# A change to a kernel

A Trainium2 kernel in raw Bass. Each change is traced through the code before it is run; then its result is given, and at the end why.

## The inputs

From the reference program:

~~~python
kernel_name = 'mk_xattn_ffn_d1_seqx_r8_0ee34e'
~~~

The reference program's inputs, by name, type and shape:

~~~text
x: float32 [16, 256, 128]
ctx_1024: float32 [16, 64, 128]
mask_1x1xSxS2_if1: int32 [1, 1, 256, 64]
L0_xattn_Wq: float32 [128, 128]
L0_xattn_Wk: float32 [128, 128]
L0_xattn_Wv: float32 [128, 128]
L0_xattn_Wo: float32 [128, 128]
L0_ffn_centroids: float32 [8, 128]
L0_ffn_routing_bias: float32 [8]
L0_ffn_Wfc_r: float32 [8, 512, 128]
L0_ffn_Wproj_r: float32 [8, 128, 512]
L0_ffn_Wfc_sh: float32 [2, 512, 128]
L0_ffn_Wproj_sh: float32 [2, 128, 512]
~~~

## The kernel

This version passes the check below. Parts that the changes do not touch are left out, as marked.

~~~python
import numpy as np
from contextlib import ExitStack
import concourse.bass as bass
from concourse import mybir
F32 = mybir.dt.float32
F16 = mybir.dt.float16
I32 = mybir.dt.int32
BF16 = mybir.dt.bfloat16
ALU = mybir.AluOpType
ACT = mybir.ActivationFunctionType
AX_X = mybir.AxisListType.X
AX_XY = mybir.AxisListType.XY
P = 128
D = 128
B, S, SK = 16, 256, 64
H, DK = 16, 8
HH = H // 2
PAIRS = B // 2
TILES = B * S // P
TP = TILES // PAIRS
# ... lines 21 to 30 left out
ROW = 2 * D + 2
NG = 8
ROUNDS, REST = divmod(MAX_TILES, NG)
QUAD = 4
GRP = 32
NGRP = P // GRP
# ... lines 37 to 48 stand in the diff
def xattn_moe_kernel(nc, x, ctx_t, wq_t, wk_t, wv_t, wo_t, cent_t, rbias, wfc_t, wproj_t, out, gathered, results):
    with ExitStack() as stack:
        def sb(name, shape, dt=F32):
            return stack.enter_context(nc.sbuf_tensor(name, shape, dt))
        def sem(name):
            return stack.enter_context(nc.semaphore(name))
# ... lines 55 to 57 left out
        centH = sb("centH", [P, EXPERTS], F16)
        centL = sb("centL", [P, EXPERTS], F16)
        bias8 = sb("bias8", [P, EXPERTS])
        ident = sb("ident", [P, P])
        negI = sb("negI", [P, P], BF16)
        eps = sb("eps", [P, 1])
        zero = sb("zero", [P, 1])
# ... lines 65 to 71 stand in the diff
        mv = sb("mv", [P, TILES, 2])
        sd = sb("sd", [P, TILES])
        rstd = sb("rstd", [P, TILES])
        shift = sb("shift", [P, TILES])
# ... lines 76 to 84 left out
        xs = sb("xs", [P, TILES, ROW], F16)
# ... lines 86 to 88 left out
        E = sb("E", [P, 4, HH, P, 2])
        oT = sb("oT", [P, 2, 2, P])
        x2 = sb("x2", [P, 2, TILES * P], F16)
        wfcH = sb("wfcH", [P, NE, F], F16)
        wfcL = sb("wfcL", [P, NE, F], F16)
        wprojH = sb("wprojH", [P, NE, FC * D], F16)
        wprojL = sb("wprojL", [P, NE, FC * D], F16)
        gate = sb("gate", [P, 2, TILES])
        ident16 = sb("ident16", [P, P], F16)
        before = sb("before", [P, P], BF16)
        ones16 = sb("ones16", [P, P], BF16)
        member = sb("member", [P, EXPERTS, TILES], BF16)
        newrow = sb("newrow", [P, EXPERTS, TILES])
        region = sb("region", [P, EXPERTS, TILES])
        tile_no = sb("tile_no", [P, MAX_TILES, EXPERTS])
        slot = sb("slot", [P, 2, TILES], I32)
        token = sb("token", [P, 2, TILES], I32)
# ... lines 106 to 113 stand in the diff
        xnT = x2_rest[:, B * SK:B * SK + 2 * TP * P].rearrange("p (j t) -> p j t", j=2)
        q_flat = qRep[:].rearrange("p a g q -> p (a g q)")
        xg = q_flat[:, 0:NG * 2 * ROW].rearrange("p (k s r) -> p k s r", k=NG, s=2)
        xgT = q_flat[:, NG * 2 * ROW:NG * 2 * ROW + 4 * GT].rearrange("p (k l q) -> p k l q", k=2, l=2)
# ... lines 118 to 120 left out
        NR = 12
        rt = E_flat[:, 0:NR * TILES * EXPERTS].rearrange("p (n t e) -> p n t e", n=NR, t=TILES)
        hid = sb("hid", [P, FC, BANK])
# ... lines 124 to 130 stand in the diff
        wq, wk, wv = (xs_flat[:, 4 * D + 2 * D * i:6 * D + 2 * D * i].bitcast(F32)
                      for i in range(3))
        row_of = [q_flat[:, a * HH * S:(a + 1) * HH * S] for a in range(PAIRS)]
# ... lines 134 to 137 left out
        select = row_of[5][:, 0:2 * QUARTER * P].rearrange("p (l g m) -> p l g m", l=2, g=QUARTER)
# ... lines 139 to 142 left out
                 x2_flat[:, 0:4 * 2 * F].bitcast(F32).rearrange("p (e n) -> p e n", n=F)]
        high_w, low_w = ([w[:, lo:hi] for w, (lo, hi) in zip(ws, WEIGHT_PARTS)] for ws in (
            (wfcH, wfcH, wfcH, wprojH, wprojH), (wfcL, wfcL, wfcL, wprojL, wprojL)))
# ... lines 146 to 157 stand in the diff
        t2_ps = banks[:, 6:8, :]
        r_ps = banks[:, 6, :]
        rank_ps, tot_ps = (banks[:, 6, i * 256:i * 256 + 256].rearrange("p (e t) -> p e t", e=EXPERTS)
                           for i in (0, 1))
        up_ps = [banks[:, i, :] for i in (0, 1, 2, 3)]
        dn_ps = [banks[:, i, :] for i in (4, 5)]
        g_ps = [banks[:, i, 0:BANK // 2].bitcast(F16).rearrange("p (l q) -> p l q", l=2) for i in (6, 7)]
        ctx_loaded, wq_loaded, wo_loaded = sem("ctx_loaded"), sem("wq_loaded"), sem("wo_loaded")
        x_loaded = [sem(f"x_loaded{q}") for q in range(4)]
        weights_loaded, small_loaded = [sem(f"weights_loaded{i}") for i in range(5)], sem("small_loaded")
        masks = sem("masks")
        k_ready, v_ready = sem("k_ready"), sem("v_ready")
        khi_ready, klo_ready, V_ready = sem("khi_ready"), sem("klo_ready"), sem("V_ready")
        select_ready, wqP_ready, inv_step = sem("select_ready"), sem("wqP_ready"), sem("inv_step")
        spread, spread_out = ([sem(f"{n}{i}") for i in range(2)] for n in ("spread", "spread_out"))
        q_stored = [sem(f"q_stored{j}") for j in range(2)]
        q_loaded = [sem(f"q_loaded{a}") for a in range(PAIRS)]
        qhi_ready, qlo_ready = sem("qhi_ready"), sem("qlo_ready")
        high_ready, low_ready = ([sem(f"{n}_ready{i}") for i in range(5)] for n in ("high", "low"))
        weight_scaled, raw_scaled = sem("weight_scaled"), [sem(f"raw_scaled{i}") for i in (3, 4)]
        ln_step = sem("ln_step")
# ... lines 179 to 185 stand in the diff
        o_ready, oT_ready, y_ready, x_added = (sem(n) for n in ("o_ready", "oT_ready", "y_ready", "x_added"))
        xn2_ready, x2_added, t2_ready, hi_ready, lo_ready, x2_ready = (
            sem(n) for n in ("xn2_ready", "x2_added", "t2_ready", "hi_ready", "lo_ready", "x2_ready"))
        ln2_step, seed_ready, newton_step, rstd2_ready = (
            sem(n) for n in ("ln2_step", "seed_ready", "newton_step", "rstd2_ready"))
        route_ready, rstep, rneed, rexp = (sem(n) for n in ("route_ready", "rstep", "rneed", "rexp"))
        up_ready, h_ready, dn_ready, acc_done = (
            sem(n) for n in ("up_ready", "h_ready", "dn_ready", "acc_done"))
        late_ready, late_added = sem("late_ready"), sem("late_added")
        h32_ready, hlo_ready, gh32_ready, ghlo_ready = (
            sem(n) for n in ("h32_ready", "hlo_ready", "gh32_ready", "ghlo_ready"))
        member_ready, rank_ready, slot_ready, token2_ready, table_ready = (
            sem(n) for n in ("member_ready", "rank_ready", "slot_ready", "token2_ready", "table_ready"))
        scattered = [sem(f"scattered{i}") for i in range(2)]
        padding_ready, padded = sem("padding_ready"), sem("padded")
        xg_loaded = [sem(f"xg_loaded{i}") for i in range(NG)]
        gT_ready, xgT_ready, gup_ready, gh_ready, gdn_ready, yg_ready = (
            sem(n) for n in ("gT_ready", "xgT_ready", "gup_ready", "gh_ready", "gdn_ready", "yg_ready"))
        yg_stored = [sem(f"yg_stored{i}") for i in range(NG)]
        yk_loaded = [sem(f"yk_loaded{i}") for i in range(PAIRS)]
        own_waits = sem("own_waits")
        gate_ready, gated = sem("gate_ready"), sem("gated")
        combined, combined_half = sem("combined"), sem("combined_half")
        stored = sem("stored")
        block = stack.enter_context(nc.Block())
        @block.sync
        def _(sp):
            sp.dma_start(ctxT, ctx_t).then_inc(ctx_loaded, 16)
            sp.dma_start(wk, wk_t).then_inc(ctx_loaded, 16)
            sp.dma_start(wv, wv_t).then_inc(ctx_loaded, 16)
            xv = x.rearrange("(q t p c) d -> q p t (c d)", q=4, p=P, c=2)
            Xv = X[:].rearrange("p (q a) b c d -> p q (a b) (c d)", q=4)
            for q in range(4):
                sp.dma_start(Xv[:, q], xv[q]).then_inc(x_loaded[q], 16)
                if q == 0:
                    sp.dma_start(wq, wq_t).then_inc(wq_loaded, 16)
            def load_weights(i):
                lo, hi = WEIGHT_PARTS[i]
                sp.dma_start(raw_w[i], (wfc_t, wproj_t)[i // 3][:, lo:hi]).then_inc(weights_loaded[i], 16)
# ... lines 225 to 228 left out
            sp.wait_ge(masks, BASICS)
            for b in range(2):
                for half in range(2):
# ... lines 232 to 244 stand in the diff
            def load_q(n, j):
                pair = 2 * n + j
                sp.wait_ge(q_stored[j], 16 * n + 16)
                if pair == 6:
# ... lines 249 to 285 stand in the diff
                n = sp.value_load(counts[0:1, e:e + 1], min_val=0, max_val=B * S) if e < EXPERTS else 0
                rows = gathered[bass.ds(n + e * REGION, GT)]
                sp.dma_start(rows.rearrange("(s p) r -> p s r", p=P), padding).then_inc(padded, 16)
            sp.wait_ge(padded, 16 * (EXPERTS + 1))
            for portion, (lo, hi) in enumerate(PORTIONS):
                sp.wait_ge(scattered[portion], 16 * 2 * (hi - lo))
            def load_tile(j, k, n):
                if n is not None:
                    sp.wait_ge(yg_stored[k], 32 * n)
                    sp.sem_inc(own_waits, 1)
                row = sp.value_load(table[0:1, 1, bass.ds(j, 1)], min_val=0, max_val=EXPERTS * REGION)
                sp.dma_start(xg[:, k], gathered[bass.ds(row, GT)].rearrange("(s p) r -> p s r", p=P)
# ... lines 298 to 300 left out
            with sp.Fori(1, ROUNDS) as n:
# ... lines 302 to 305 left out
            for k in range(NG):
                sp.wait_ge(yg_stored[k], 32 * (ROUNDS + (k < REST)))
            rv = results.rearrange("(a p n) d -> a p (n d)", a=PAIRS, p=P)
            for a in range(PAIRS):
                sp.dma_start(yk[:, a].rearrange("p k t d -> p (k t d)"), rv[a]).then_inc(yk_loaded[a], 16)
            for a in range(PAIRS):
                sp.wait_ge(combined, a + 1)
                sp.dma_start(ov[:, a], Xo[:, a]).then_inc(stored, 16)
            sp.wait_ge(stored, 16 * PAIRS)
        @block.gpsimd
        def _(pool):
            g = nc.gpsimd
            built = [0]
            def then(ins):
                built[0] += 1
                ins.then_inc(masks, 1)
                pool.wait_ge(masks, built[0])
# ... lines 323 to 326 left out
            then(g.memset(zero[:], 0.0))
            then(g.memset(wo[:], 0.0))
            then(g.memset(negI[:], 0.0))
# ... lines 330 to 336 stand in the diff
                then(g.memset(vPad[j][:], 0.0))
            then(g.memset(consts[:, 2], W_SCALE))
            then(g.iota(iota8[:], [[-1, EXPERTS]], base=EXPERTS, channel_multiplier=0,
# ... lines 340 to 348 left out
            then(g.iota(region[:], [[REGION, EXPERTS], [0, TILES]], base=0, channel_multiplier=0,
# ... lines 350 to 354 left out
            assert built[0] == BUILT, built
# ... lines 356 to 373 left out
            def normalise(k, u):
                pool.wait_ge(rz_ready, u + 1)
                for half in range(2):
                    heads = E[:, k, half * HH // 2:half * HH // 2 + HH // 2]
                    g.tensor_tensor(heads, heads, rZ[:, k % 2, :].unsqueeze(1).unsqueeze(3).broadcast_to([P, HH // 2, P, 2]),
# ... lines 379 to 419 left out
            pool.wait_ge(raw_ready, UNITS)
            g.memset(padding, 0.0).then_inc(padding_ready, 1)
            pool.wait_ge(padding_ready, 1)
            g.iota(padding[:, :, 2 * D:ROW].bitcast(I32), [[0, 2], [0, 1]], base=SKIP, channel_multiplier=0
                   ).then_inc(padding_ready, 1)
            for portion, (lo, hi) in enumerate(PORTIONS):
                for k in range(2):
# ... lines 427 to 434 left out
                    for i in range(lo, hi):
# ... lines 436 to 439 left out
            def results_out(i, k):
                pool.wait_ge(yg_ready, i + 1)
                pool.sem_inc(own_waits, 1)
                for h in range(2):
                    g.indirect_dma_start(
                        out=results,
                        out_offset=bass.IndirectOffsetOnAxis(ap=xg[:, k, h, 2 * D:ROW].bitcast(I32), axis=0),
# ... lines 447 to 454 left out
        def _(act):
            s = nc.scalar
            act.wait_ge(masks, BASICS)
            s.activation(tables[:, 0:1], eps[:], ACT.Sqrt, bias=eps[:])
            for half in range(2):
                act.wait_ge(k_ready, half + 1)
                s.activation(ks[:, 0, half], k_ps[half], ACT.Copy).then_inc(khi_ready, 1)
            def deviation(q):
                tiles = slice(2 * TP * q, 2 * TP * q + 2 * TP)
                act.wait_ge(mv_ready, q + 1)
                s.activation(sd[:, tiles], mv[:, tiles, 1], ACT.Sqrt, bias=eps[:]).then_inc(sd_ready, 1)
            def highs(part, lo, hi):
                if part == 0:
                    act.wait_ge(weights_loaded[0], 16)
                for e in range(lo, hi):
                    if part:
                        act.wait_ge(weight_scaled, WEIGHT_PARTS[part][0] + e + 1 - WEIGHT_PARTS[1][0])
                    s.activation(high_w[part][:, e], raw_w[part][:, e], ACT.Copy, scale=1.0 if part else W_SCALE
                                 ).then_inc(high_ready[part], 1)
            def high_and_scaled(part, e):
# ... lines 475 to 477 left out
                s.activation(high_w[part][:, e], w, ACT.Copy, scale=W_SCALE).then_inc(high_ready[part], 1)
                s.activation(w, w, ACT.Copy, scale=W_SCALE).then_inc(raw_scaled[part - 3], 1)
            def spread_k_out(half):
                act.wait_ge(spread[0], half + 1)
                s.activation(kRep[:, :, half * QUARTER:half * QUARTER + 2].rearrange("p a g s -> p g a s"),
                             spread_ps[half][0].rearrange("p g (a s) -> p g a s", s=SK), ACT.Copy).then_inc(spread_out[0], 1)
            def first_norm(pair):
                act.wait_ge(rstd_ready, pair // 2 + 1)
                if pair > 1:
                    act.wait_ge(t_ready, pair - 1)
                j = pair % 2
                for i in range(TP):
                    at = slice(pair * TP + i, pair * TP + i + 1)
                    last = s.activation(xn[:, j, i], X[:, pair, i // 2, i % 2, :], ACT.Identity,
                                        bias=shift[:, at], scale=rstd[:, at])
                last.then_inc((xn_ready, xn1_ready)[j], 1)
            def copy_xnT(pair):
                act.wait_ge(t_ready, pair + 1)
                s.activation(xnT[:, pair % 2], t_in[pair], ACT.Copy).then_inc(xnT_ready, 1)
            def high_q(pair):
                act.wait_ge(q_ready, pair + 1)
                if pair > 1:
                    act.wait_ge(q_stored[pair % 2], 16 * (pair // 2))
                s.activation(qs[:, pair % 2, 0], q_in[pair], ACT.Copy).then_inc(qhi_ready, 1)
            def spread_v(j, pair):
                for b in range(2):
                    r = slice(64 * b, 64 * b + 64)
                    dst = vPad[j][r].rearrange("p a (h s) -> p a h s", s=GRP + DK)[:, :, :, 2 * DK * b:2 * DK * b + DK]
                    src = V[r, pair, :].rearrange("p (a h d) -> p a h d", a=2, d=DK)
                    last = s.activation(dst, src, ACT.Copy)
                last.then_inc(vPad_ready, 1)
            spread_k_out(0)
            deviation(0)
            first_norm(1)
            spread_k_out(1)
            for pair in range(2):
                copy_xnT(pair)
# ... lines 515 to 560 stand in the diff
                act.wait_ge(o_ready, u + 1)
                s.activation(oT[:, k % 2], o_ps[:, 0:2 * P], ACT.Copy).then_inc(oT_ready, 1)
            def exps(u, k, again):
                if again:
                    act.wait_ge(o_ready, u - 3)
                for i in range(2):
                    act.wait_ge(s_ready, 2 * u + i + 1)
                    s.activation(E[:, k, 4 * i:4 * i + 4].rearrange("p g q o -> p g o q"),
                                 scores[:, 2 * i:2 * i + 2].rearrange("p b (g o q) -> p (b g) o q", o=2, q=P), ACT.Exp,
                                 scale=DK ** -0.5).then_inc(exp_done, 1)
            def second_norm(n, j, again):
                pair = 2 * n + j
                act.wait_ge(rstd2_ready, n + 1)
                if again:
                    act.wait_ge(lo_ready, pair - 1)
                for i in range(TP):
                    at = slice(j * TP + i, j * TP + i + 1)
                    last = s.activation(xn[:, j, i], X[:, pair, i // 2, i % 2, :], ACT.Identity,
                                        bias=shift2[:, at], scale=rstd2[:, at])
                last.then_inc(xn2_ready, 1)
                act.wait_ge(xn2_ready, pair + 1)
                s.activation(xs[:, bass.ds(pair * TP, TP), 0:D], xn[:, j], ACT.Copy).then_inc(hi_ready, 1)
            def add_norm(n, j):
                pair = 2 * n + j
                act.wait_ge(xn2_ready, pair + 1)
                for i in range(TP):
                    xv = X[:, pair, i // 2, i % 2, :]
                    at = slice(j * TP + i, j * TP + i + 1)
                    last = s.activation(xv, xv, ACT.Identity, bias=shift2[:, at], scale=rstd2p1[:, at])
                last.then_inc(x2_added, 1)
            def copy_x2(pair):
                act.wait_ge(t2_ready, pair + 1)
                s.activation(x2[:, :, bass.ds(pair * BANK, BANK)], t2_ps, ACT.Copy).then_inc(x2_ready, 1)
            def four_units(n, first=False, second=False, third=False, last=False):
                for k in range(4):
# ... lines 596 to 603 left out
                    if first or second:
                        prologue_rest(u)
                    if k == 0 and not (first or second):
                        second_norm(n - 2, 1, not third)
                    if k == 1 and not first:
                        spread_v(1, 2 * n + 1)
                    if k in (1, 2) and not (first or second):
# ... lines 611 to 614 left out
                    if k == 3 and not last:
                        spread_v(0, 2 * n + 2)
                if second:
                    act.wait_ge(low_ready[3], 6)
                if not first:
                    second_norm(n - 1, 0, not second)
            four_units(0, first=True)
            four_units(1, second=True)
# ... lines 623 to 636 left out
            def sigmoid_exps(portion):
                lo, hi = PORTIONS[portion]
                act.wait_ge(rneed, 2 * portion + 2)
                s.activation(rt[:, 1:3, lo:hi], rt[:, 1:3, lo:hi], ACT.Exp, scale=-1.0).then_inc(rexp, 1)
# ... lines 641 to 658 left out
            s.activation(r1[:, 4:6], r1[:, 4:6], ACT.Exp).then_inc(rexp, 1)
# ... lines 660 to 690 left out
        def _(dve):
            v = nc.vector
            v.memset(select, 0.0).then_inc(select_ready, 1)
            dve.wait_ge(select_ready, 1)
# ... lines 695 to 703 stand in the diff
                own = range(8 * q, 8 * q + 8)
                for i in own:
                    last = v.bn_stats(stats1[:, i, :], X[:, i // 4, i // 2 % 2, i % 2, :])
# ... lines 707 to 711 left out
            def inverse(i):
                tiles = slice(2 * TP * i, 2 * TP * i + 2 * TP)
                dve.wait_ge(sd_ready, i + 1)
                v.reciprocal(rstd[:, tiles], sd[:, tiles]).then_inc(inv_step, 1)
                dve.wait_ge(inv_step, i + 1)
                v.scalar_tensor_tensor(shift[:, tiles], mv[:, tiles, 0], -1.0, rstd[:, tiles], ALU.mult, ALU.mult
                                       ).then_inc(rstd_ready, 1)
            def first_norm():
                for i in range(TP):
                    last = v.tensor_scalar(xn[:, 0, i], X[:, 0, i // 2, i % 2, :], mv[:, i:i + 1, 0],
                                           rstd[:, i:i + 1], ALU.subtract, ALU.mult)
                last.then_inc(xn_ready, 1)
            def lows(part, lo, hi):
                for e in range(lo, hi):
# ... lines 726 to 728 left out
            def low_q(pair):
                dve.wait_ge(qhi_ready, pair + 1)
                v.tensor_tensor(qs[:, pair % 2, 1], q_in[pair], qs[:, pair % 2, 0], ALU.subtract).then_inc(qlo_ready, 1)
# ... lines 732 to 734 left out
            def spread_k_out(half):
                dve.wait_ge(spread[1], half + 1)
                v.tensor_copy(kRep[:, :, half * QUARTER + 2:half * QUARTER + 4].rearrange("p a g s -> p g a s"),
                              spread_ps[half][1].rearrange("p g (a s) -> p g a s", s=SK)).then_inc(spread_out[1], 1)
# ... lines 739 to 741 left out
            inverse(0)
            first_norm()
            dve.wait_ge(wq_loaded, 16)
            v.tensor_copy(wqP.rearrange("p (h x g) -> p h x g", h=2, g=QUARTER),
                          wq.rearrange("p (h g x) -> p h x g", h=2, g=QUARTER)).then_inc(wqP_ready, 1)
            for half in range(2):
                spread_k_out(half)
            for pair in range(2):
                low_q(pair)
            first_stats(1)
# ... lines 752 to 761 stand in the diff
                dve.wait_ge(x_added, 4 * n + 2 * j + 2)
                for i in own:
                    last = v.bn_stats(stats[:, i, :], X[:, 2 * n + j, i // 2 % 2, i % 2, :])
# ... lines 765 to 781 left out
            def max_heads(u, k):
                dve.wait_ge(raw_ready, u + 1)
                v.tensor_reduce(Mx[:, k % 2, :], scores.rearrange("p b (h q) -> p q (b h)", q=P),
                                AX_X, ALU.max).then_inc(max_ready, 1)
            def sum_heads(u, k):
                dve.wait_ge(exp_done, 2 * u + 2)
# ... lines 788 to 799 left out
                v.tensor_tensor(centL[:], cent[:], centH[:], ALU.subtract).then_inc(rstep, 1)
            def four_units(n, first, second):
                for k in range(4):
# ... lines 803 to 808 stand in the diff
                    if k == 3 and not first:
                        deviation_seed(n - 1, not second)
                    if not (first and k == 0):
# ... lines 812 to 819 stand in the diff
                        pair_stats(n - 1, k - 1)
            four_units(0, True, False)
            four_units(1, False, True)
# ... lines 823 to 826 left out
            def late_low(pair, j):
                tiles = slice(pair * TP, pair * TP + TP)
# ... lines 829 to 851 left out
            def then(ins):
                steps[0] += 1
                ins.then_inc(rstep, 1)
                dve.wait_ge(rstep, steps[0])
            cum, tot = (rt[:, i].rearrange("p t e -> p (t e)").rearrange("p (e t) -> p e t", e=EXPERTS)
                        for i in (10, 11))
            def scores_in(portion):
                lo, hi = PORTIONS[portion]
                t, tok8 = slice(lo, hi), [P, hi - lo, EXPERTS]
                dve.wait_ge(route_ready, portion + 1)
                raw = r_ps[:, 0:(hi - lo) * EXPERTS].rearrange("p (t e) -> p t e", e=EXPERTS)
# ... lines 863 to 866 left out
            def choose(portion, i=None):
                def low(c):
                    if i is not None:
                        low_hidden(i, c)
                lo, hi = PORTIONS[portion]
                t, tok8 = slice(lo, hi), [P, hi - lo, EXPERTS]
                def all8(x):
                    return x.unsqueeze(2).broadcast_to(tok8)
                def pick(scores_, slot, k):
                    then(v.tensor_reduce(r1[:, k, t], scores_, AX_X, ALU.max))
                    then(v.tensor_tensor(rt[:, slot, t], scores_, all8(r1[:, k, t]), ALU.is_equal))
                    then(v.tensor_tensor(rt[:, slot, t], rt[:, slot, t], iota8[:].unsqueeze(1).broadcast_to(tok8),
                                         ALU.mult))
                    then(v.tensor_reduce(r1[:, k + 1, t], rt[:, slot, t], AX_X, ALU.max))
                    then(v.tensor_tensor(rt[:, slot + 1, t], rt[:, slot, t], all8(r1[:, k + 1, t]), ALU.is_equal))
# ... lines 882 to 885 left out
                low(0)
                then(v.scalar_tensor_tensor(rt[:, 7, t], rt[:, 6, t], -4.0, rt[:, 4, t], ALU.mult, ALU.add))
                pick(rt[:, 7, t], 8, 2)
                low(1)
                v.tensor_tensor(member[:, :, t].rearrange("p e t -> p t e"), rt[:, 6, t], rt[:, 9, t], ALU.add
                                ).then_inc(member_ready, 1)
                low(2)
                low(3)
            def place(portion, i):
                lo, hi = PORTIONS[portion]
                t = slice(lo, hi)
                dve.wait_ge(rank_ready, portion + 1)
                then(v.tensor_copy(tot[:, :, t], tot_ps[:, :, 0:hi - lo]))
# ... lines 899 to 901 left out
                if hi == TILES:
                    then(v.tensor_copy(counts[:], cum[:, :, TILES - 1]))
                c = cum[:, :, t]
                then(v.tensor_tensor(c, c, tot[:, :, t], ALU.subtract))
                then(v.tensor_tensor(c, c, rank_ps[:, :, 0:hi - lo], ALU.add))
                then(v.tensor_tensor(c, c, region[:, :, t], ALU.add))
                low_hidden(i, 0)
                for k, hot in enumerate((6, 9)):
                    then(v.tensor_tensor(rt[:, 5, t], rt[:, hot, t], c.rearrange("p e t -> p t e"), ALU.mult))
                    then(v.tensor_reduce(r1[:, 9, t], rt[:, 5, t], AX_X, ALU.add))
                    then(v.tensor_copy(slot[:, k, t], r1[:, 9, t]))
                    low_hidden(i, k + 1)
                v.tensor_copy(xs[:, t, 2 * D:ROW].bitcast(I32), token[:, 0, t].unsqueeze(2)).then_inc(slot_ready, 1)
# ... lines 915 to 920 left out
            def second_rows(portion):
                lo, hi = PORTIONS[portion]
                dve.wait_ge(scattered[portion], 16 * (hi - lo))
                v.tensor_copy(xs[:, lo:hi, 2 * D:ROW].bitcast(I32), token[:, 1, lo:hi].unsqueeze(2)
# ... lines 925 to 951 left out
            for j in range(2):
                pair = PAIRS - 2 + j
                for i in range(TP):
                    at = j * TP + i
                    last = v.tensor_scalar(xn[:, j, i], X[:, pair, i // 2, i % 2, :], mv2[:, at, 0:1],
                                           y[:, at:at + 1], ALU.subtract, ALU.mult)
# ... lines 958 to 971 left out
            then(v.tensor_copy(r1[:, 9, 0:EXPERTS], counts[:]))
            nt, end = r1[:, 10, 0:EXPERTS], r1[:, 11, 0:EXPERTS]
            then(v.tensor_scalar(tiles_of[:], r1[:, 9, 0:EXPERTS], float(GT - 1), None, ALU.add))
# ... lines 975 to 990 left out
            for n, hot in enumerate((6, 9)):
                then(v.tensor_tensor(rt[:, 5], rt[:, hot], rt[:, 3], ALU.mult))
                then(v.tensor_reduce(r1[:, 4 + n], rt[:, 5], AX_X, ALU.add))
# ... lines 994 to 1004 left out
            then(v.tensor_tensor(r1[:, 6], r1[:, 4], r1[:, 5], ALU.max))
            v.tensor_tensor(r1[:, 4], r1[:, 4], r1[:, 6], ALU.subtract).then_inc(rneed, 1)
            v.tensor_tensor(r1[:, 5], r1[:, 5], r1[:, 6], ALU.subtract).then_inc(rneed, 1)
# ... lines 1008 to 1013 left out
            then(v.tensor_tensor(r1[:, 7], r1[:, 4], r1[:, 5], ALU.add))
            then(v.reciprocal(r1[:, 8], r1[:, 7]))
            for n in range(2):
                v.tensor_tensor(gate[:, n], r1[:, 4 + n], r1[:, 8], ALU.mult).then_inc(gate_ready, 1)
# ... lines 1018 to 1064 left out
        def _(pe):
# ... lines 1066 to 1072 left out
            def spread_k(half):
                pe.wait_ge(klo_ready, half + 1)
                for side in range(2):
                    if half and side:
                        pe.wait_ge(spread_out[0], 1)
                    for g in range(2):
                        o = spread_ps[half][side][:, g, :]
                        t.matmul(o, select[:, 0, 2 * side + g], ks[:, 0, half], start=True, stop=False)
                        last = t.matmul(o, select[:, 1, 2 * side + g], ks[:, 1, half], start=False, stop=True)
                    last.then_inc(spread[side], 1)
            pe.wait_ge(select_ready, 2)
# ... lines 1084 to 1090 stand in the diff
                                        start=True, stop=True)
                    last.then_inc(v_ready, 1)
            pe.wait_ge(masks, BASICS)
# ... lines 1094 to 1113 stand in the diff
                        last = t.matmul(q_in[pair][64 * b:64 * b + 64, S * half:S * half + S],
                                        wqP[:, 64 * half:64 * half + 64], xnT[:, pair % 2, S * b:S * b + S],
                                        start=True, stop=True)
                last.then_inc(q_ready, 1)
            for pair in range(2):
                transposes(pair)
# ... lines 1120 to 1145 stand in the diff
                for i in range(4):
                    last = t.matmul(scores[:, i, :], negI[:], Mx[:, k % 2, :].unsqueeze(1).broadcast_to([P, 4, P]),
                                    start=False, stop=True, skip_group_check=True)
                    if i % 2:
                        last.then_inc(s_ready, 1)
            def weighted_values(u, k, half):
                pe.wait_ge(attn_ready, 2 * u + half + 1)
                for odd in range(2):
                    for j in range(NGRP):
                        at = 2 * j * (GRP + DK) + odd * GRP
                        last = t.matmul(o_ps[GRP * j:GRP * j + GRP, P * half:P * half + P],
                                        vPad[k // 2][:, half, at:at + GRP], E[:, k, half * HH // 2 + j, :, odd],
                                        start=(odd == 0), stop=(odd == 1))
                if half:
                    last.then_inc(o_ready, 1)
            def project_out(u, k, first):
# ... lines 1162 to 1165 left out
                    for half in range(2):
                        last = t.matmul(y_ps[:, D * b:D * b + D], oT[:, k % 2, half], wo[:, b, half],
                                        start=(half == 0), stop=(half == 1))
# ... lines 1169 to 1183 stand in the diff
                        project_out(u - 3, (k - 3) % 4, first and k == 3)
                    values = not (first and k < 2)
                    if values:
                        if k % 2 == 0:
                            pe.wait_ge(vPad_ready, 2 * n + k // 2)
# ... lines 1189 to 1196 left out
                    if n == 2 and k == 1:
                        pe.wait_ge(qlo_ready, PAIRS)
# ... lines 1199 to 1216 left out
            pe.wait_ge(vPad_ready, PAIRS)
# ... lines 1218 to 1221 left out
            for part, (lo, hi) in enumerate(WEIGHT_PARTS):
                pe.wait_ge(low_ready[part], hi - lo)
            def route(portion):
                lo, hi = PORTIONS[portion]
                pe.wait_ge(x2_ready, hi // TP)
                for i in range(lo, hi):
                    tok = slice(P * i, P * i + P)
                    o = r_ps[:, EXPERTS * (i - lo):EXPERTS * (i - lo) + EXPERTS]
# ... lines 1230 to 1233 left out
            def ranks(portion):
                lo, hi = PORTIONS[portion]
                pe.wait_ge(member_ready, portion + 1)
                t.matmul(rank_ps[:, :, 0:hi - lo], before[:], member[:, :, lo:hi], start=True, stop=True)
                t.matmul(tot_ps[:, :, 0:hi - lo], ones16[:], member[:, :, lo:hi], start=True, stop=True
                         ).then_inc(rank_ready, 1)
            def shared_up(pair, e, i, c, first=False):
                if not first:
                    pe.wait_ge(h_ready, i * FC + c - 3)
                f = slice(c * P, c * P + P)
# ... lines 1244 to 1247 left out
            def shared_expert(pair, j, e, i, dn_reused=True, first=False, last=False):
                for c in range(FC):
# ... lines 1250 to 1256 left out
                    for q in range(TP):
                        o, tok, f = dn_ps[j][:, P * q:P * q + P], slice(P * q, P * q + P), slice(c * D, c * D + D)
                        t.matmul(o, hidH[:, e, c, tok], wprojL[:, e, f], start=(e == 0 and c == 0 and q == 0),
                                 stop=False, skip_group_check=True)
                        t.matmul(o, hidH[:, e, c, tok], wprojH[:, e, f], start=False, stop=False,
                                 skip_group_check=True)
                        last_product = t.matmul(o, hidL[:, e, c, tok], wprojH[:, e, f], start=False,
                                                stop=(e == 1 and c == FC - 1), skip_group_check=True)
# ... lines 1265 to 1272 left out
            pe.wait_ge(exp_done, 2 * UNITS)
# ... lines 1274 to 1325 left out
            def routed_down(i, k, e, first):
# ... lines 1327 to 1330 left out
                for h in range(2):
                    for c in range(FC):
                        o, tok, f = dn_ps[j][:, P * h:P * h + P], slice(P * h, P * h + P), bass.ds(c * D, D)
# ... lines 1334 to 1400 left out
~~~

## The check

Each version is built for the chip and then run in the instruction-level simulator with its race detector on. The run must end, and the outputs must be finite and agree with the reference within bounds. A version can fail by a data race, a semaphore race, a deadlock, NaN or inf, wrong values, a read of memory that it has not written, or a refusal by the build. The simulator fills memory that was never written with NaN and refuses most reads of bytes that still belong to an earlier tile.

## Change 1, to the kernel above

~~~diff
--- before.py
+++ after.py
@@ -37,12 +37,10 @@
 LATE = PAIRS // 2
 PORTIONS = ((0, TILES - 2 * TP), (TILES - 2 * TP, TILES))
 WEIGHT_PARTS = ((0, 4), (4, 6), (6, NE), (0, 6), (6, NE))
-LOW_UNITS = (3, 5, 6, 7)
 WEIGHT_UNITS = ((), ((3, 0),), ((3, 1),), ((3, 2),), ((3, 3),), ((3, 4), (3, 5)), ((4, 0), (4, 1)), ((4, 2), (4, 3)))
 LN2_STEPS = 5
 QUARTER = 4
-BASICS, BUILT = 6, 23
-PAD_PARTS = 4 * QUARTER
+BASICS, BUILT = 6, 22
 SKIP = 1 << 20
 NBANK = 8
 BANK = 512
@@ -65,7 +63,7 @@
         tables = sb("tables", [P, 2])
         V = sb("V", [P, PAIRS, D])
         kRep = sb("kRep", [P, PAIRS, HH, SK], F16)
-        kPad = sb("kPad", [P, 2, 2, HH, 2, SK], F16)
+        spare = sb("spare", [P, 2 * ROW + 2 * 12 * TILES], F16)
         vPad = [sb(f"vPad{j}", [P, 2, HH * (GRP + DK)]) for j in range(2)]
         qRep = sb("qRep", [P, PAIRS, HH, S], F16)
         xn = sb("xn", [P, 2, TP, D])
@@ -106,8 +104,7 @@
         counts = sb("counts", [P, EXPERTS], I32)
         tiles_of = sb("tiles_of", [P, EXPERTS], I32)
         table = sb("table", [P, 2, -(-MAX_TILES // QUAD) * QUAD], I32)
-        kPad_flat = kPad[:].rearrange("p j o g b s -> p (j o g b s)")
-        padding = kPad_flat[:, 0:2 * ROW].rearrange("p (s r) -> p s r", s=2)
+        padding = spare[:, 0:2 * ROW].rearrange("p (s r) -> p s r", s=2)
         x2_flat = x2[:].rearrange("p l t -> p (l t)")
         x2_rest = x2_flat[:, B * S:].bitcast(F32)
         ctxT = x2_rest[:, 0:B * SK].rearrange("p (a b s) -> p a b s", a=PAIRS, b=2)
@@ -124,7 +121,7 @@
         q_rows = nc.dram_tensor("q_rows", (PAIRS, 2, P, 2 * S), F16, kind="Internal").ap()
         hidH, hidL = (E_flat[:, 4096 + 2048 * l:6144 + 2048 * l].bitcast(F16).rearrange(
             "p (j c n) -> p j c n", j=2, c=FC) for l in (0, 1))
-        r1 = kPad_flat[:, 2 * ROW:2 * ROW + 2 * 12 * TILES].bitcast(F32).rearrange("p (n t) -> p n t", n=12)
+        r1 = spare[:, 2 * ROW:2 * ROW + 2 * 12 * TILES].bitcast(F32).rearrange("p (n t) -> p n t", n=12)
         stats1 = Z[:].rearrange("p k q -> p (k q)")[:, 0:TILES * 6].rearrange("p (t s) -> p t s", s=6)
         xs_flat = xs[:].rearrange("p t r -> p (t r)")
         wqP = xs_flat[:, 0:2 * D].bitcast(F32)
@@ -146,12 +143,12 @@
         iota8 = sb("iota8", [P, EXPERTS])
         banks = stack.enter_context(nc.psum_tensor("banks", [P, NBANK, BANK], F32))
         k_ps = [banks[:, i, :] for i in (0, 1)]
-        v_ps = [banks[:, i, :] for i in (4, 5)]
+        v_ps = [banks[:, i, :] for i in (0, 1)]
         spread_ps = [[banks[:, 2 * i:2 * i + 2, :] for i in sides] for sides in ((1, 3), (0, 1))]
         t_ps = [banks[:, i, :] for i in (4, 5)]
         q_ps = [banks[:, i, :] for i in (6, 7)]
-        t_in = [t_ps[0], t_ps[1], t_ps[0], t_ps[1]] + 4 * [banks[:, 6, :]]
-        q_in = [q_ps[0], q_ps[1], q_ps[0], q_ps[1]] + 4 * [banks[:, 7, :]]
+        t_in = t_ps + (PAIRS - 2) * [banks[:, 6, :]]
+        q_in = q_ps + (PAIRS - 2) * [banks[:, 7, :]]
         scores = banks[:, 0:4, :]
         o_ps = banks[:, 4, :]
         y_ps = banks[:, 5, :]
@@ -179,7 +176,7 @@
         mv_ready, sd_ready, rstd_ready = sem("mv_ready"), sem("sd_ready"), sem("rstd_ready")
         xn_ready, xn1_ready, t_ready, xnT_ready, q_ready = (
             sem(n) for n in ("xn_ready", "xn1_ready", "t_ready", "xnT_ready", "q_ready"))
-        kPad_loaded, vPad_ready = [sem(f"kPad_loaded{j}") for j in range(2)], sem("vPad_ready")
+        vPad_ready = sem("vPad_ready")
         raw_ready, max_ready, s_ready = sem("raw_ready"), sem("max_ready"), sem("s_ready")
         exp_done, z_ready, rz_ready, attn_ready = (
             sem(n) for n in ("exp_done", "z_ready", "rz_ready", "attn_ready"))
@@ -232,13 +229,6 @@
                     for j in range(NGRP):
                         sp.dma_start(wo[GRP * j + 2 * DK * b:GRP * j + 2 * DK * (b + 1), b, half, :],
                                      wo_t[64 * half + 2 * DK * j:64 * half + 2 * DK * (j + 1), :]).then_inc(wo_loaded, 16)
-            def pad_k(pair, lo=0, hi=PAD_PARTS):
-                j = pair % 2
-                if pair > 1:
-                    sp.wait_ge(raw_ready, 2 * pair - 2)
-                for i in range(lo, hi):
-                    r = slice(DK * i, DK * i + DK)
-                    sp.dma_start(kPad[r, j, i % 2, :, i // 2 % 2], kRep[r, pair]).then_inc(kPad_loaded[j], 16)
             def store_q(n, j):
                 sp.wait_ge(qlo_ready, 2 * n + j + 1)
                 sp.dma_start(q_rows[2 * n + j].rearrange("l p n -> p l n"), qs[:, j]).then_inc(q_stored[j], 16)
@@ -249,37 +239,23 @@
                     sp.wait_ge(low_ready[1], 2)
                 if pair == 7:
                     sp.wait_ge(q_stored[0], 16 * n + 16)
-                src = q_rows[pair].rearrange("l (r g) n -> (l r) (g n)", g=QUARTER)
-                for i in range(2):
-                    sp.dma_start(qRep[64 * i:64 * i + 64, pair].rearrange("p g q -> p (g q)"), src
-                                 ).then_inc(q_loaded[pair], 16)
+                for l in range(2):
+                    src = q_rows[pair, l].rearrange("(r g) n -> r (g n)", g=QUARTER)
+                    for i in range(2):
+                        sp.dma_start(qRep[2 * i + l:P:4, pair].rearrange("p g q -> p (g q)"), src
+                                     ).then_inc(q_loaded[pair], 16)
             sp.dma_start(cent[:], cent_t).then_inc(small_loaded, 16)
             sp.dma_start(bias8[:], rbias).then_inc(small_loaded, 16)
-            sp.wait_ge(masks, BASICS + 2)
-            for side in range(2):
-                sp.wait_ge(spread_out[side], 2)
-            pad_k(0, 0, 4)
-            store_q(0, 0)
-            pad_k(0, 4, 6)
-            store_q(0, 1)
-            pad_k(0, 6, 9)
-            load_q(0, 0)
-            pad_k(0, 9)
-            load_q(0, 1)
+            for j in range(2):
+                store_q(0, j)
+            for j in range(2):
+                load_q(0, j)
             for part in range(3, 5):
                 load_weights(part)
-            pad_k(1)
-            for j in range(2):
-                store_q(1, j)
-            for j in range(2):
-                load_q(1, j)
-            for n in range(2, PAIRS // 2):
+            for n in range(1, PAIRS // 2):
                 for j in range(2):
-                    pad_k(2 * n + j - 2)
                     store_q(n, j)
                     load_q(n, j)
-            for pair in range(PAIRS - 2, PAIRS):
-                pad_k(pair)
             sp.wait_ge(padding_ready, 2)
             sp.wait_ge(table_ready, 1)
             for e in range(EXPERTS + 1):
@@ -330,7 +306,6 @@
             assert built[0] == BASICS, built
             then(g.affine_select(out=negI[:], in_=negI[:], compare_op=ALU.not_equal, fill=-1.0, base=0,
                                  pattern=[[-1, P]], channel_multiplier=1))
-            then(g.memset(kPad_flat, 0.0))
             for i, value in enumerate((1.5, 1.0)):
                 then(g.memset(consts[:, i], value))
             for j in range(2):
@@ -515,46 +490,30 @@
             for pair in range(2):
                 high_q(pair)
             highs(0, 0, 4)
+            act.wait_ge(masks, BUILT)
+            for i in range(2):
+                act.wait_ge(v_ready, i + 1)
+                s.activation(V[:, 4 * i:4 * i + 4], v_ps[i], ACT.Copy).then_inc(V_ready, 1)
             deviation(1)
-            for pair in range(2, 4):
-                first_norm(pair)
+            act.wait_ge(V_ready, 2)
+            spread_v(0, 0)
+            first_norm(2)
             deviation(2)
-            for pair in range(2, 4):
-                copy_xnT(pair)
+            first_norm(3)
+            highs(1, 0, 2)
             deviation(3)
-            highs(1, 0, 2)
-            for pair in range(2, 4):
-                high_q(pair)
             s.activation(tables[:, 1:2], eps[:], ACT.Exp)
-            act.wait_ge(masks, BUILT)
             def prologue_rest(u):
+                if 0 < u < PAIRS - 1:
+                    high_q(u + 1)
+                if u < PAIRS - 2:
+                    copy_xnT(u + 2)
+                if 0 < u < PAIRS - 3:
+                    first_norm(u + 3)
                 if u == 0:
-                    for i in range(2):
-                        act.wait_ge(v_ready, i + 1)
-                        s.activation(V[:, 4 * i:4 * i + 4], v_ps[i], ACT.Copy).then_inc(V_ready, 1)
-                    act.wait_ge(V_ready, 2)
-                    spread_v(0, 0)
-                    first_norm(4)
-                    highs(2, 0, 2)
+                    highs(2, 0, 4)
                 if u == 1:
-                    copy_xnT(4)
                     spread_v(1, 1)
-                    highs(2, 2, 4)
-                if u == 2:
-                    high_q(4)
-                    first_norm(5)
-                if u == 3:
-                    copy_xnT(5)
-                    first_norm(6)
-                if u == 4:
-                    high_q(5)
-                    copy_xnT(6)
-                    first_norm(7)
-                if u == 5:
-                    high_q(6)
-                    copy_xnT(7)
-                if u == 6:
-                    high_q(7)
                 for part, e in WEIGHT_UNITS[u]:
                     high_and_scaled(part, e)
             def copy_o(u, k):
@@ -695,9 +654,9 @@
             dve.wait_ge(masks, BASICS)
             groups = ident[:].rearrange("p (b g x) -> p g b x", b=2, g=QUARTER)
             for low in range(2):
-                m = select[:, low].rearrange("p g (s i b x) -> p g s i b x", s=2, i=2, b=2)
+                m = select[:, low].rearrange("p g (b x s i) -> p g b x s i", s=2, i=2, b=2)
                 for i in range(2):
-                    last = v.tensor_copy(m[:, :, low, i], groups)
+                    last = v.tensor_copy(m[:, :, :, :, low, i], groups)
             last.then_inc(select_ready, 1)
             def first_stats(q):
                 dve.wait_ge(x_loaded[q], 16)
@@ -752,10 +711,6 @@
             inverse(1)
             first_stats(2)
             first_stats(3)
-            inverse(2)
-            inverse(3)
-            for pair in range(2, 4):
-                low_q(pair)
             def pair_stats(n, j):
                 step = LN2_STEPS * n + 2 * j
                 own = range(j * TP, j * TP + TP)
@@ -803,6 +758,8 @@
                     u = 4 * n + k
                     max_heads(u, k)
                     if first and k == 0:
+                        inverse(2)
+                        inverse(3)
                         lows(0, 0, 4)
                     if first and k == 1:
                         split_centroids()
@@ -812,8 +769,8 @@
                         if not (first and k < 3):
                             dve.wait_ge(attn_ready, 2 * u - 4)
                         sum_heads(u - 1, (k - 1) % 4)
-                    if (first or second) and u in LOW_UNITS:
-                        low_q(4 + LOW_UNITS.index(u))
+                    if second or first and k > 1:
+                        low_q(u)
                     if not (first and k < 3):
                         add_attention(u - 3, (k + 1) % 2, 2 * n + (k - 3) // 2)
                     if k in (1, 2) and not first:
@@ -1084,7 +1041,7 @@
             for half in range(2):
                 spread_k(half)
             def project_v():
-                pe.wait_ge(xnT_ready, 4)
+                pe.wait_ge(spread_out[0], 2)
                 for i in range(2):
                     for p in range(4):
                         last = t.matmul(v_ps[i][:, D * p:D * p + D], ctxT[:, 4 * i + p].rearrange("p b s -> p (b s)"), wv,
@@ -1094,20 +1051,16 @@
             pe.wait_ge(wqP_ready, 1)
             def transposes(pair):
                 pe.wait_ge((xn_ready, xn1_ready)[pair % 2], pair // 2 + 1)
-                if pair in (2, 3):
-                    pe.wait_ge(xnT_ready, pair - 1)
-                if pair == 4:
-                    pe.wait_ge(qlo_ready, 3)
-                if pair > 4:
+                if pair == 2:
+                    pe.wait_ge(qlo_ready, 1)
+                if pair > 2:
                     pe.wait_ge(xnT_ready, pair)
                 for i in range(TP):
                     last = t.transpose(t_in[pair][:, P * i:P * i + P], xn[:, pair % 2, i, :], ident[:])
                 last.then_inc(t_ready, 1)
             def project_q(pair):
                 pe.wait_ge(xnT_ready, pair + 1)
-                if pair in (2, 3):
-                    pe.wait_ge(qlo_ready, pair - 1)
-                if pair > 3:
+                if pair > 1:
                     pe.wait_ge(qlo_ready, pair)
                 for half in range(2):
                     for b in range(2):
@@ -1120,26 +1073,26 @@
             pe.wait_ge(spread_out[1], 1)
             for pair in range(2):
                 project_q(pair)
-            for pair in range(2, 4):
-                transposes(pair)
-            for pair in range(2, 4):
-                project_q(pair)
+            project_v()
             pe.wait_ge(masks, BUILT)
             def prologue_rest(u):
-                if u in (2, 4, 5, 6):
-                    project_q(4 + (2, 4, 5, 6).index(u))
-                if u in (1, 3, 4, 5):
-                    transposes(4 + (1, 3, 4, 5).index(u))
+                if 0 < u < PAIRS - 1:
+                    project_q(u + 1)
+                if u < PAIRS - 2:
+                    transposes(u + 2)
             def raw_scores(u, k, pair, first):
-                for i in range(4):
-                    if not first and i % 2 == 0:
-                        pe.wait_ge(exp_done, 2 * u + i // 2 - 1)
-                    for h in range(4 * i, 4 * i + 4):
-                        at = 2 * (h // 2 % QUARTER) + h // HH
-                        last = t.matmul(scores[:, i, P * (h % 4):P * (h % 4) + P],
-                                        kPad[:, k // 2, h % 2, h // 2].rearrange("p b s -> p (b s)"),
-                                        qRep[:, pair, at, P * (k % 2):P * (k % 2) + P],
-                                        start=(h % 4 == 0), stop=False, skip_group_check=True)
+                for i in range(2):
+                    if not first:
+                        pe.wait_ge(exp_done, 2 * u + i - 1)
+                    for odd in range(2):
+                        for g in range(QUARTER * i, QUARTER * i + QUARTER):
+                            h = 2 * g + odd
+                            at = 2 * (g % QUARTER) + g // QUARTER
+                            for b in range(2):
+                                r = slice(GRP * (2 * b + odd), GRP * (2 * b + odd) + GRP)
+                                last = t.matmul(scores[64 * b:64 * b + 64, h // 4, P * (h % 4):P * (h % 4) + P],
+                                                kRep[r, pair, g], qRep[r, pair, at, P * (k % 2):P * (k % 2) + P],
+                                                start=(h % 4 == 0), stop=False, skip_group_check=True)
                 last.then_inc(raw_ready, 1)
             def minus_max(u, k):
                 pe.wait_ge(max_ready, u + 1)
@@ -1169,15 +1122,13 @@
                 last.then_inc(y_ready, 1)
             for side in range(2):
                 pe.wait_ge(spread_out[side], 2)
+            pe.wait_ge(V_ready, 2)
             def four_units(n, first=False, inputs=False):
                 for k in range(4):
                     u = 4 * n + k
                     if k % 2 == 0:
-                        pe.wait_ge(kPad_loaded[k // 2], 16 * PAD_PARTS * (n + 1))
-                        pe.wait_ge(q_loaded[2 * n + k // 2], 32)
+                        pe.wait_ge(q_loaded[2 * n + k // 2], 64)
                     raw_scores(u, k, 2 * n + k // 2, first and k == 0)
-                    if first and k == 0:
-                        project_v()
                     if first and k == 3:
                         pe.wait_ge(wo_loaded, 16 * 4 * NGRP)
                     if not (first and k < 3):
~~~

### Trace

1. The hunks, in order.
 - Constants: `LOW_UNITS` and `PAD_PARTS` go, and `BUILT` becomes 22.
 - Buffers: `kPad` (4096 fp16) becomes `spare` (2*258 + 24*32 = 1284 fp16), which holds `padding` and `r1`.
 - PSUM: `v_ps` moves from banks 4,5 to 0,1. `t_in` and `q_in` use banks 6 and 7 from pair 2 on.
 - Semaphores: `kPad_loaded` goes.
 - SP: `pad_k` and two waits go. `load_q` issues four DMAs into every fourth partition. The store/load order is simpler.
 - Pool: one memset goes.
 - ACT: V copies and `spread_v(0, 0)` come earlier; `prologue_rest` becomes regular.
 - DVE: `select` columns are permuted; `inverse(2)`, `inverse(3)` and `low_q` move into units.
 - PE: `project_v` moves, the waits of `transposes`/`project_q` change, `raw_scores` uses 32-row operands, and waits on `V_ready` and `q_loaded` 64 appear.

2. Mask count. One `then(...)` disappears, the kPad memset, so 23 becomes 22, as the assert needs. The removed `wait_ge(masks, BASICS + 2)` guarded only that memset among the visible uses. `wo` still has `wait_ge(masks, BASICS)`. Closed.

3. `select` layout. `groups` is [p, g, b, x] with x=16, and `m[:, :, :, :, low, i]` is also [p, g, b, x]. Output column = 64b + 4x + 2*low + i. With x = 8*odd + d, a `kRep` partition is 64b + 32*odd + 4d + 2*low + i. The slice `GRP * (2 * b + odd)` is therefore exactly batch b, head parity odd. Both i values and both low values are written, after the memset.

4. Does `qRep` match? `wqP` is ordered (h x g), so a `q_in` row is 64b + 4x + g. "(r g) n -> r (g n)" gives r = 16b + x and free index g*512 + half*256 + q. The destination partition is 4r + 2i + l = 64b + 4x + 2i + l. In K bit 1 is the low part; in q bit 0 is. The four residues are hi·hi, hi·lo, lo·hi and lo·lo, a complete product. `at = 2 * (g % QUARTER) + g // QUARTER` is 2*(g within half) + half, which agrees. The starts 0..3 with step 4 cover all 128 partitions, so no NaN rows remain. The DMA steps partitions in dim 0 alone. Four DMAs of 16 give 64 per pair semaphore, the value waited for.

5. `raw_scores` banks and flags. For i=0, odd=0: g=0,1 write bank 0 at columns 0 and 256; g=2,3 write bank 1. Each has b=0 on partitions 0-63 and b=1 on 64-127. odd=1 then writes columns 128 and 384 of the same banks. `start` is true for h%4 == 0, namely odd=0 with even g, the first write of each bank in each partition half. The Trainium skill's PSUM page says that the clear covers the bank times the quadrants written, so b=1's clear does not touch b=0. Later writes find clear bits on disjoint columns and overwrite. `minus_max` then finds every bit set and adds. i=1 does the same in banks 2,3. The values are right.

6. Can different row tiles collide? The same page says that two TensorE writes from different row tiles into one bank × quadrant at once collide. Rows 0 and 64 share a bank but write different quadrants. Rows 0 and 32 share bank × quadrant: the last odd=0 write to bank 0 is g=1, and the first odd=1 write is g=0. Between them stand g=2 and g=3 on row tile 0, bank 1. Those queue on the same row tile, and matmuls start and end in program order, so g=3 starts a full 128-column stream after g=1 has streamed; odd=1 starts no earlier than g=3. From odd=1 to the next i, and from i=1 to whatever follows, the bank changes. The loop order keeps them apart in time, though no semaphore does. A residual risk if the detector wants a semaphore here.

7. Operand legality. Stationary is [32, 64], moving [32, 128], output [64, 128] at partition 0 or 64. Both inputs start at the same partition among 0/32/64/96, which the Trainium skill's TensorE page allows as tile positions. Both are fp16, and the output is one quarter of a bank.

8. `scores` reuse. `exp_done` >= 2u+i-1 covers half i of unit u-1, and g//2 is 2i or 2i+1, so the banks match. `raw_ready` sits on the last matmul, and matmuls complete in order.

9. `v_ps` in banks 0,1. Earlier users are `k_ps` (read before `spread_k`, through `klo_ready`) and `spread_ps[1][0]`, banks 0:2, read by ACT, which sets `spread_out[0]` to 2. `project_v` waits for that. `raw_scores(0)` waits for `V_ready` 2 and both `spread_out` at 2, covering banks 0-3. Closed.

10. Banks 6 and 7. `transposes(2)` overwrites `q_in[0]` after `qlo_ready` 1; `low_q` itself follows `high_q`. `project_q(2)` overwrites `q_in[1]` after `qlo_ready` 2. `transposes(3)` waits `xnT_ready` 3, `project_q(3)` waits `qlo_ready` 3; a middle trip, pair 5, waits 5 and 5. The last, pair 7, waits 7 and 7. `xnT[:, 0]` is rewritten for pair 2 after `transposes(2)`, which PE completes after `project_q(0)`.

11. Can it deadlock? At u=0, ACT `copy_xnT(2)` needs `transposes(2)`, which needs `first_norm(2)` and `low_q(0)`, both in the prologue. At u=1, `high_q(2)` needs `project_q(2)` (`qlo_ready` 2), and `first_norm(4)` needs `inverse(2)`, run by DVE in unit 0 with `sd` from ACT's prologue. At u=4, `project_q(5)` waits for `low_q(4)` in DVE unit 4, whose `high_q(4)` ran in ACT unit 3. At u=6, `project_q(7)` waits for `low_q(6)`, the same unit pairing as before the change. `inverse(1)` waits for `deviation(1)`, now behind the V copies; those need `project_v`, which needs `xnT` and `spread_out`. No cycle appears.
 `highs(2, 0, 4)` now wants `weight_scaled` 6 in unit 0 instead of 4; its producer is left out.

12. Removed SP waits. The old `spread_out` waits also stood ahead of `load_q(0, ...)`. `store_q(0, 0)` waits for `qlo_ready` 1. DVE's `low_q(0)` follows both its `spread_k_out` calls, and ACT's `high_q(0)` follows its own; each of those waited for PE's spread matmuls. The order survives. Pair 6 keeps `low_ready[1]`, and pair 7 keeps `q_stored[0]`.

13. `spare` first writes. `padding` is memset before its iota and its DMA. The visible `r1` rows are written over each portion before being read. Offset 516 fp16 is 1032 bytes, fit for the fp32 bitcast. SBUF use shrinks.

14. `spread_v(0, 0)` follows `masks` BUILT and `V_ready` 2; `vPad_ready` still counts pairs in order. `xs` rows holding `wqP` are first overwritten by `second_norm(0, 0)`, after ACT's `high_q(7)` waited for `q_ready` 8.

15. Weighing: no fault is established. The riskiest new access is odd=1's write to a bank just written by another row tile; two matmuls per row tile into the other bank separate them, and matmuls complete in order. Residual doubts are a stricter detector there and the unseen `weight_scaled` producer. The forecast is a pass.

Verdict before the run: it passes the check (chance of passing: 70 in 100).

### Result

The version failed with a data race.

~~~text
PsumBankConflict: PSUM bank conflict (core 0): PE WRITE(banks) and the earlier PE WRITE(banks) both use PSUM bank 0, partitions 0-31, and nothing orders them: the earlier instruction is PE instruction #47 and engine PE is only synchronized with PE instructions through #44. PSUM collision: two Tensor Engine matmuls from different row tiles (stationary operands at SBUF partitions 0 and 32, tiling mode 32x64) write the same PSUM bank quadrant (partitions 0-63 and 0-63) without ordering. The PE array runs different row tiles of one tiling mode concurrently; on trn2 this is NRT error 1004 (PSUM_COLLISION) at 4 or more fp32 columns per matmul and silently wrong sums at 1-2 columns.
Prior Instruction I-3472 :  PE Matmult out=[dt.float32@banks_set+256:[[4096, 64], [1, 128]]] in=[dt.float16@qRep_set+512:[[16384, 32], [1, 128]], dt.float16@kRep_set+64:[[4096, 32], [1, 64]]] start_tensor_calc=False stop_tensor_calc=False tile_size=(32, 64) tile_position=(0, 0) 
Current Instruction I-3478 :  PE Matmult out=[dt.float32@banks_set+128:[[4096, 64], [1, 128]]] in=[dt.float16@qRep_set+524288:[[16384, 32], [1, 128]], dt.float16@kRep_set+131072:[[4096, 32], [1, 64]]] start_tensor_calc=False stop_tensor_calc=False tile_size=(32, 64) tile_position=(32, 0) 
~~~

## Trying a fix

Step 6 found this pair: I-3472 is g=1, odd=0 on row tile 0 and I-3478 is g=0, odd=1 on row tile 32, both in bank 0. Queue order does not order them. Separate banks for the parities, with `exps` following, need no wait.

~~~diff
--- before.py
+++ after.py
@@ -525,6 +525,6 @@
                 for i in range(2):
                     act.wait_ge(s_ready, 2 * u + i + 1)
-                    s.activation(E[:, k, 4 * i:4 * i + 4].rearrange("p g q o -> p g o q"),
-                                 scores[:, 2 * i:2 * i + 2].rearrange("p b (g o q) -> p (b g) o q", o=2, q=P), ACT.Exp,
+                    s.activation(E[:, k, 4 * i:4 * i + 4].rearrange("p g q o -> p o g q"),
+                                 scores[:, 2 * i:2 * i + 2].rearrange("p b (g q) -> p b g q", q=P), ACT.Exp,
                                  scale=DK ** -0.5).then_inc(exp_done, 1)
             def second_norm(n, j, again):
@@ -1087,11 +1087,11 @@
                     for odd in range(2):
                         for g in range(QUARTER * i, QUARTER * i + QUARTER):
-                            h = 2 * g + odd
                             at = 2 * (g % QUARTER) + g // QUARTER
+                            c = P * (g % QUARTER)
                             for b in range(2):
                                 r = slice(GRP * (2 * b + odd), GRP * (2 * b + odd) + GRP)
-                                last = t.matmul(scores[64 * b:64 * b + 64, h // 4, P * (h % 4):P * (h % 4) + P],
+                                last = t.matmul(scores[64 * b:64 * b + 64, 2 * i + odd, c:c + P],
                                                 kRep[r, pair, g], qRep[r, pair, at, P * (k % 2):P * (k % 2) + P],
-                                                start=(h % 4 == 0), stop=False, skip_group_check=True)
+                                                start=(g % QUARTER == 0), stop=False, skip_group_check=True)
                 last.then_inc(raw_ready, 1)
             def minus_max(u, k):
~~~

Each bank and partition half now takes raw scores from one row tile. Its first matmul, g % 4 == 0, still carries `start`. Half i keeps banks 2i and 2i+1, so `exp_done` and `s_ready` still fit; the maximum ignores head order, and `E` keeps its layout. A left-out reader of `scores` by head would break. The first failure may also hide a race or deadlock in the moved prologue, which keeps the chance moderate. Chance of passing: 80 in 100.

The patched version passed the check.

The run confirms that the conflict is gone and that the outputs still agree; the patched version was not run on a chip. The patch cures the fault by placement: it adds no wait, and concurrency between the row tiles stays allowed. It gives up no part of the change. The matmul and `exps` hunks depend on each other, and no run tested either alone. No printed line shows another place to mend.

## Why change 1 failed

The rule is on the Trainium skill's PSUM page: TensorE writes from different row tiles of one tiling mode into one bank × quadrant need synchronization that software supplies. Before the change, `kPad[:, ...]` gave every raw score all 128 rows, so there was only one row tile.

On a chip an overlap gives error 1004. Whether this pair, with five matmuls between, overlaps there was not run; the g=2 and g=3 matmuls on row tile 0 may separate the two writes, which is no guarantee.

The trace in hindsight. Step 6 went wrong. It found the right pair, then closed it with "The loop order keeps them apart in time, though no semaphore does." It took in-order start and completion, with matmuls in between, for synchronization between row tiles. As the message says, the PE array runs different row tiles of one tiling mode concurrently. The check includes a race detector, so an estimate of streaming time could not serve as an order. Two facts of the printed code sufficed: `h // 4` does not separate the values of `odd`, and nothing waits between the `odd` trips.

Step 7 checked that the tile positions are legal, which says nothing about shared banks. Step 15 ranked the right place as the riskiest, yet still forecast a pass. Its other doubt, the `weight_scaled` count of 6, is unchanged in the patched version, which passed.

To carry over. When a change splits full-height matmuls into operands on several row tiles, list for each PSUM bank × quadrant every row tile that writes it. Two row tiles with no synchronization between them can be reported by this check as a conflict, as here with five matmuls in between; loop order alone is not synchronization.
